# A change to a kernel

A Trainium2 kernel in raw Bass. Each change is traced through the code before it is run; then its result is given, and at the end why.

## The inputs

From the reference program:

~~~python
kernel_name = 'mk_macaron_d2_jaxref_r8_700f4f'
~~~

The reference program's inputs, by name, type and shape:

~~~text
L0_attn_x: float32 [4, 1024, 128]
L0_attn_weight: float32 [2048, 128]
L0_ffn_router_w: float32 [128, 64]
L0_ffn_shared_gate_w: float32 [128, 64]
L0_ffn_shared_up_w: float32 [128, 64]
L0_ffn_shared_down_w: float32 [64, 128]
L0_ffn_expert_gate_k: float32 [64, 128, 64]
L0_ffn_expert_up_k: float32 [64, 128, 64]
L0_ffn_expert_down_k: float32 [64, 64, 128]
L1_attn_Wq: float32 [128, 128]
L1_attn_Wk: float32 [128, 128]
L1_attn_Wv: float32 [128, 128]
L1_attn_gate_W: float32 [128, 128]
L1_attn_gate_b: float32 [128]
L1_attn_p_W: float32 [128, 128]
L1_attn_p_b: float32 [128]
L1_attn_clock_W: float32 [128, 1]
L1_attn_clock_b: float32 [1]
L1_attn_out_W: float32 [128, 128]
L1_attn_out_b: float32 [128]
L1_attn_ln1_g: float32 [128]
L1_attn_ln1_b: float32 [128]
L1_attn_ln2_g: float32 [128]
L1_attn_ln2_b: float32 [128]
L1_attn_mlp_W1: float32 [128, 512]
L1_attn_mlp_b1: float32 [512]
L1_attn_mlp_W2: float32 [512, 128]
L1_attn_mlp_b2: float32 [128]
L1_ffn_wf: float32 [128, 128]
L1_ffn_uf: float32 [128, 128]
L1_ffn_bf: float32 [128]
L1_ffn_wi: float32 [128, 128]
L1_ffn_ui: float32 [128, 128]
L1_ffn_bi: float32 [128]
L1_ffn_wc: float32 [128, 128]
L1_ffn_uc: float32 [128, 128]
L1_ffn_bc: float32 [128]
L1_ffn_wo: float32 [128, 128]
L1_ffn_uo: float32 [128, 128]
L1_ffn_bo: float32 [128]
L1_ffn_in_c: float32 [128]
~~~

## The kernel

This version passes the check below. Parts that the changes do not touch are left out, as marked.

~~~python
import math
from contextlib import ExitStack
import concourse.bass as bass
from concourse import mybir
from concourse.alu_op_type import AluOpType as ALU
F32 = mybir.dt.float32
F32R = mybir.dt.float32r
ACT = mybir.ActivationFunctionType
ds = bass.ds
P = 128
BATCH, T = 4, 1024
TOKENS = BATCH * T
BANK = 512
CHUNKS = TOKENS // BANK
HALVES = T // BANK
# ... lines 16 to 23 left out
HEADS, HEAD = 16, 8
QUAD = 4
TILES = T // P
def sb_in(ctx, nc):
    def sb(name, shape, dt=F32):
        return ctx.enter_context(nc.sbuf_tensor(name, shape, dt))
# ... lines 30 to 32 left out
    def sem(name):
        handles.append(nc.alloc_semaphore(name=f"{tag}_{name}"))
        return handles[-1]
# ... lines 36 to 40 left out
def after(eng, sem, count):
    if isinstance(count, int) and count <= 0:
        return
    eng.wait_ge(sem, count)
def wait_apart(eng, sem, count, passed):
    eng.wait_ge(sem, count)
    eng.sem_inc(passed, 1)
def f(ap):
    return ap.bitcast(F32)
# ... lines 50 to 57 left out
def product(pe, out, w, x, first=True, last=True):
    (w_hi, w_lo), (x_hi, x_lo) = w, x
    pe.matmul(out, w_lo, x_hi, start=first, stop=False, skip_group_check=True)
    pe.matmul(out, w_hi, x_lo, start=False, stop=False, skip_group_check=True)
    return pe.matmul(out, w_hi, x_hi, start=False, stop=last, skip_group_check=True)
def load_constants(nc, loads, exact):
    with ExitStack() as ctx:
        sem = sems_in(ctx, nc, "constants")
# ... lines 66 to 85 left out
    sb = sb_in(ctx, nc)
# ... lines 87 to 90 left out
def layernorm(nc, tag, psum, consts, x, n_hi, n_lo, affine=None, keep=None,
              splits=(), loads=(), copies=None, x_dram=None):
    inv, eps, identity, row_pick = consts["inv"], consts["eps"], consts["identity"], consts["row_pick"]
    PARTS_OF_CHUNK = BANK // P
    COLUMNS = TOKENS // P
    RING = 4
    MEAN, SCALE, VARIANCE, TURNED = 0, 2, 6, 7
    VECTOR_LOWS = (2, 5, 7)
    with ExitStack() as ctx:
        sb, sem = sb_in(ctx, nc), sems_in(ctx, nc, tag)
# ... lines 101 to 104 left out
        inverse_rows = sb(f"{tag}_inverse_rows", [2 * COLUMNS, P], F32R)
        normal = sb(f"{tag}_normal", [P, RING, BANK])
        mean_ready, centered_ready, squares_ready = sem("mean"), sem("centered"), sem("squares")
        variance_ready, deviation_ready, inverse_ready, turned = sem("variance"), sem("deviation"), sem("inverse"), sem("turned")
        rows_high, rows_ready, scale_ready, scaled_ready = sem("rows_high"), sem("rows"), sem("scale"), sem("scaled")
        normal_ready = scaled_ready if affine is None else sem("normal")
        high_ready = sem("high")
# ... lines 112 to 225 left out
def route_and_share(nc, tag, psum, consts, router, weights, n_hi, n_lo, mask, x):
    identity = consts["identity"]
    gate, up, down = weights
    with ExitStack() as ctx:
        sb, sem = sb_in(ctx, nc), sems_in(ctx, nc, tag)
# ... lines 231 to 242 left out
        rest_ready, chosen_ready, total_ready, inverse_ready = sem("rest"), sem("chosen"), sem("total"), sem("inverse")
        routed_ready, routed_turned, mask_high, mask_ready = sem("routed"), sem("routed_turned"), sem("mask_high"), sem("mask")
        up_ready, share_ready, silu_ready, hidden_ready = sem("up"), sem("share"), sem("silu"), sem("hidden")
        high_ready, low_ready, down_ready, added = sem("high"), sem("low"), sem("down"), sem("added")
        passed = sem("passed")
        LOGITS, MASK, TURNED, GATE, UP = 0, 1, 2, 4, 6
        DOWN = GATE
        def tokens(c):
            return ds(c * BANK, BANK)
        with nc.Block() as block:
# ... lines 253 to 266 left out
                def step(c, j, last):
                    if not last:
                        logits(c + 1, 1 - j)
                    after(pe, added, c - 1)
                    product(pe, psum[:, GATE + j, :], gate, (n_hi[:, tokens(c)], n_lo[:, tokens(c)]))
                    product(pe, psum[:, UP + j, :], up, (n_hi[:, tokens(c)], n_lo[:, tokens(c)])).then_inc(up_ready, 1)
                    if not last:
                        turn_affinity(c + 1, 1 - j)
                    if not (isinstance(c, int) and c == 0):
                        down_product(c - 1, 1 - j)
                    after(pe, mask_ready, c)
                    pe.wait_ge(routed_ready, c * 4 + 4)
                    for q in range(4):
                        turn = pe.transpose(psum[:, MASK, q * P:(q + 1) * P],
                                            routed[:, j, q, :, :].rearrange("p a e -> p (a e)"), identity)
                    turn.then_inc(routed_turned, 1)
# ... lines 283 to 292 left out
                def step(c, j, last):
                    if not last:
                        affinities(c + 1, 1 - j)
                    act.wait_ge(up_ready, c + 1)
                    after(act, silu_ready, c - 1)
                    act.activation(share[:, j, :], psum[:, GATE + j, :], ACT.Sigmoid).then_inc(share_ready, 1)
                    act.wait_ge(hidden_ready, c + 1)
                    after(act, down_ready, c - 1)
                    act.copy(hi[:, j, :], hidden[:, j, :]).then_inc(high_ready, 1)
# ... lines 302 to 304 left out
            def _(dve):
# ... lines 306 to 338 left out
                def step(c, j, last):
                    pick(c, j)
                    if not (isinstance(c, int) and c == 0):
                        leave(c - 1, 1 - j)
                    dve.wait_ge(share_ready, c + 1)
                    dve.scalar_tensor_tensor(out=silu[:, j, :], in0=share[:, j, :], scalar=0.25,
                                             in1=psum[:, GATE + j, :], op0=ALU.mult,
                                             op1=ALU.mult).then_inc(silu_ready, 1)
                    dve.wait_ge(silu_ready, c + 1)
                    after(dve, low_ready, c - 1)
                    dve.tensor_tensor(hidden[:, j, :], silu[:, j, :], psum[:, UP + j, :],
                                      ALU.mult).then_inc(hidden_ready, 1)
# ... lines 351 to 355 left out
            def _(pool):
                def step(c, j, last):
                    pool.wait_ge(high_ready, c + 1)
                    pool.tensor_tensor(lo[:, j, :], hidden[:, j, :], f(hi[:, j, :]), ALU.subtract).then_inc(low_ready, 1)
                each_chunk(pool, step)
def experts(nc, tag, psum, consts, dram, w_hi, w_lo, n_hi, n_lo, mask, x):
    gate_dram, up_dram, down_dram = dram
    PER = CHUNKS * GROUP
    GATE, UP, SPREAD, DOWN = 0, 2, 4, 6
    with ExitStack() as ctx:
        sb, sem = sb_in(ctx, nc), sems_in(ctx, nc, tag)
# ... lines 367 to 377 left out
        down_done, added, passed = sem("down"), sem("added"), sem("passed")
# ... lines 379 to 391 left out
        with nc.Block() as block:
            @block.sync
            def _(sp):
                def load(k, parity, source_group):
                    splits = k * (2 * PARTS) + PARTS * (parity - 1)
                    if isinstance(splits, int):
                        after(sp, low_split, splits)
                    else:
                        wait_apart(sp, low_split, splits, passed)
                    for m, source in enumerate((gate_dram, up_dram, down_dram)):
                        sp.dma_start(raw[:, parity, m, :],
                                     source[:, ds(source_group * COLS, COLS)]).then_inc(loaded[parity], 16)
# ... lines 404 to 410 left out
            def _(pe):
                def down(k, parity, pair, j, p):
# ... lines 413 to 416 left out
                    bank = DOWN + ((j + 1) % 2 if chunk_before else j)
# ... lines 418 to 420 left out
                    if pm == 0:
                        count = (k * (2 * CHUNKS) + pair * 2) + (parity * CHUNKS + j - chunk_before - 1)
# ... lines 423 to 448 left out
            def _(act):
                def high(n, p):
                    act.wait_ge(hidden_ready, n + 1)
                    after(act, down_done, n - (GROUP - 1))
                    act.copy(hi[:, p, :], hidden[:, p % 2, :]).then_inc(high_ready, 1)
                def body(k, parity, pair):
                    for j in range(2):
                        for p in range(GROUP):
# ... lines 457 to 460 left out
                            if not isinstance(n, int) or n > 0:
                                high(n - 1, (p - 1) % GROUP)
                walk(act, body)
                high(GROUPS * PER - 1, GROUP - 1)
            @block.vector
            def _(dve):
                def pick_group(group, at):
                    dve.tensor_copy(pick[:, at, :].rearrange("p (a b) -> p a b", b=HIDDEN),
                                    consts["expert_rows"][:, ds(group * (2 * GROUP), 2 * GROUP)].unsqueeze(2)
                                    .to_broadcast([P, 2 * GROUP, HIDDEN])).then_inc(picked, 1)
                def add(k, parity, pair, j):
                    chunks = (k * (2 * CHUNKS) + pair * 2) + (parity * CHUNKS + j)
                    if isinstance(chunks, int) and chunks <= 0:
                        return
                    tokens = ds(pair * (2 * BANK) + (j - 1) * BANK, BANK)
                    if j == 0 and isinstance(pair, int):
                        tokens = slice(TOKENS - BANK, TOKENS)
                    dve.wait_ge(down_done, chunks * GROUP)
                    dve.tensor_tensor(x[:, tokens], x[:, tokens], psum[:, DOWN + (j + 1) % 2, :],
                                      ALU.add).then_inc(added, 1)
                def body(k, parity, pair):
                    if isinstance(pair, int):
                        after(dve, mask_spread, k * (2 * PER) + parity * PER)
                        pick_group(k * 2 + (parity + 1), 1 - parity)
                    for j in range(2):
                        for p in range(GROUP):
# ... lines 487 to 496 left out
                            if p == 0 and j == 0 and not isinstance(pair, int):
                                dve.wait_ge(loaded[1 - parity], next_group_loads(k, parity))
                                after(dve, down_done, k * (2 * PER) + parity * PER)
                                dve.tensor_copy(w_hi[:, 1 - parity, ds(pair - 1, 1), :],
                                                raw[:, 1 - parity, ds(pair - 1, 1), :]).then_inc(high_split, 1)
                        add(k, parity, pair, j)
# ... lines 503 to 505 left out
                add(GROUPS // 2, 0, 0, 0)
                dve.wait_ge(added, GROUPS * CHUNKS)
            @block.gpsimd
            def _(pool):
                def body(k, parity, pair):
                    for j in range(2):
                        for p in range(GROUP):
                            n = unit(k, parity, pair, j, p)
                            pool.wait_ge(high_ready, n + 1)
                            pool.tensor_tensor(lo[:, p, :], hidden[:, p % 2, :], f(hi[:, p, :]),
                                               ALU.subtract).then_inc(low_ready, 1)
                            if p == 0 and j == 1 and not isinstance(pair, int):
                                pool.wait_ge(high_split, k * (2 * PARTS) + pair + PARTS * (parity + 1))
                                pool.tensor_tensor(w_lo[:, 1 - parity, ds(pair - 1, 1), :],
                                                   raw[:, 1 - parity, ds(pair - 1, 1), :],
                                                   f(w_hi[:, 1 - parity, ds(pair - 1, 1), :]),
                                                   ALU.subtract).then_inc(low_split, 1)
                pool.sem_inc(low_split, PARTS)
                walk(pool, body)
def moe_layer(nc, tag, psum, consts, dram, x, x_dram=None):
    with ExitStack() as ctx:
        sb = sb_in(ctx, nc)
        n_hi, n_lo = sb(f"{tag}_n_hi", [P, TOKENS], F32R), sb(f"{tag}_n_lo", [P, TOKENS], F32R)
        mask = sb(f"{tag}_mask", [P, TOKENS], F32R)
        w_hi = sb(f"{tag}_w_hi", [P, 2, PARTS, COLS], F32R)
        w_lo = sb(f"{tag}_w_lo", [P, 2, PARTS, COLS], F32R)
        with ExitStack() as small:
            names = ("router", "shared_gate", "shared_up", "shared_down")
            parts, splits = matrices(nc, small, tag, dram, names)
            first_group = [(dram[name][:, 0:COLS], w_hi[:, 0, m, :], w_lo[:, 0, m, :])
                           for m, name in enumerate(("gate", "up", "down"))]
            layernorm(nc, f"{tag}_norm", psum, consts, x, n_hi[:, :], n_lo[:, :], splits=splits + first_group,
                      x_dram=x_dram)
            route_and_share(nc, f"{tag}_route", psum, consts, parts["router"], [parts[name] for name in names[1:]],
# ... lines 540 to 546 stand in the diff
        w_hi, w_lo = sb(f"{tag}_w_hi", [P, HEADS * P], F32R), sb(f"{tag}_w_lo", [P, HEADS * P], F32R)
        row_pick = consts["row_pick"]
        high_dram = nc.dram_tensor(f"{tag}_high", (P, TOKENS), F32, kind="Internal").ap()
        low_dram = nc.dram_tensor(f"{tag}_low", (P, TOKENS), F32, kind="Internal").ap()
        with ExitStack() as first:
            sb_first = sb_in(first, nc)
            n_hi, n_lo = sb_first(f"{tag}_n_hi", [P, TOKENS], F32R), sb_first(f"{tag}_n_lo", [P, TOKENS], F32R)
            layernorm(nc, f"{tag}_norm", psum, consts, x, n_hi[:, :], n_lo[:, :],
                      splits=[(dram["head_w"], w_hi[:, :], w_lo[:, :])], copies=(high_dram, low_dram))
        left = sb(f"{tag}_left", [P, 2, T], F32R)
        right = sb(f"{tag}_right", [P, 2, T], F32R)
        row_hi, row_lo = sb(f"{tag}_row_hi", [P, 2, T], F32R), sb(f"{tag}_row_lo", [P, 2, T], F32R)
# ... lines 559 to 581 stand in the diff
                for parity in range(2):
                    for j in range(QUAD):
                        for s in range(TILES):
                            step(it, parity, j, s)
            two_quads(0)
            with eng.Fori(1, ITERATIONS) as it:
                two_quads(it)
        def head(it, parity, j):
            return it * (2 * QUAD) + (parity * QUAD + j)
        def number(it, parity, j, s):
# ... lines 592 to 638 stand in the diff
                        last = product(pe, psum[:, bank, (v % 2) * 2 * P:(v % 2 + 1) * 2 * P],
# ... lines 640 to 678 stand in the diff
                        after(pe, scale_ready, (h - 1) * HALVES)
                        if isinstance(h, int):
                            pe.wait_ge(inverse_ready, h)
                        else:
# ... lines 683 to 703 stand in the diff
                def value_high(slot, i, count, pairs_done, bank=VALUES):
                    act.wait_ge(v_done, count)
                    after(act, out_done, pairs_done)
                    act.copy(v_hi[:, slot, 2 * i:2 * i + 2, :, :].rearrange("p a b c -> p (a b c)"),
                             psum[:, bank, :]).then_inc(v_high, 1)
                def step(it, parity, j, s, tail=False):
# ... lines 710 to 735 stand in the diff
                    dve.wait_ge(v_high, count)
                    at = v_lo[:, slot, 2 * i:2 * i + 2, :, :].rearrange("p a b c -> p (a b c)")
                    high = v_hi[:, slot, 2 * i:2 * i + 2, :, :].rearrange("p a b c -> p (a b c)")
                    dve.tensor_tensor(at, psum[:, bank, :], f(high), ALU.subtract).then_inc(v_low, 1)
                def step(it, parity, j, s, tail=False):
                    n = number(it, parity, j, s)
# ... lines 742 to 796 stand in the diff
                        for half in range(HALVES):
# ... lines 798 to 805 stand in the diff
    with ExitStack() as ctx:
        sb, sem = sb_in(ctx, nc), sems_in(ctx, nc, tag)
        n_hi, n_lo = sb(f"{tag}_n_hi", [P, TOKENS], F32R), sb(f"{tag}_n_lo", [P, TOKENS], F32R)
        w, splits = matrices(nc, ctx, tag, dram, ("wf", "uf", "wi", "ui", "wc", "uc", "wo", "uo"))
        layernorm(nc, f"{tag}_norm", psum, consts, x, n_hi[:, :], n_lo[:, :], splits=splits)
        gates = sb(f"{tag}_gates", [P, HALVES, 3, BANK])
        kept = sb(f"{tag}_kept", [P, HALVES, BANK])
        new = sb(f"{tag}_new", [P, HALVES, BANK])
        cell = sb(f"{tag}_cell", [P, HALVES, BANK])
        c_hi, c_lo = sb(f"{tag}_c_hi", [P, HALVES, BANK], F32R), sb(f"{tag}_c_lo", [P, HALVES, BANK], F32R)
        h = sb(f"{tag}_h", [P, HALVES, BANK])
        sums_ready, gates_ready, kept_ready, new_ready = sem("sums"), sem("gates"), sem("kept"), sem("new")
        cell_ready, high_ready, low_ready = sem("cell"), sem("high"), sem("low")
        out_ready, h_ready, added = sem("out"), sem("h"), sem("added")
        stored = sem("stored")
        OUT = 6
        with nc.Block() as block:
            @block.sync
            def _(sp):
                if out is not None:
                    for n in range(BATCH * HALVES):
                        at = slice(n * BANK, (n + 1) * BANK)
                        sp.wait_ge(added, n + 1)
                        sp.dma_start(out[:, at], x[:, at]).then_inc(stored, 16)
                    sp.wait_ge(stored, 16 * BATCH * HALVES)
            @block.tensor
            def _(pe):
                GATES = (("wf", "uf"), ("wi", "ui"), ("wc", "uc"))
                def from_input(t):
                    for half in range(HALVES):
                        at = ds(t * T + half * BANK, BANK)
                        after(pe, gates_ready, t * (3 * HALVES) + (half - 1) * 3)
                        for gate, (wn, _) in enumerate(GATES):
                            product(pe, psum[:, half * 3 + gate, :], w[wn], (n_hi[:, at], n_lo[:, at]), last=False)
                def from_cell(t):
                    for half in range(HALVES):
                        pe.wait_ge(low_ready, t * HALVES + half + 1)
                        for gate, (_, un) in enumerate(GATES):
                            product(pe, psum[:, half * 3 + gate, :], w[un], (c_hi[:, half, :], c_lo[:, half, :]),
                                    first=False).then_inc(sums_ready, 1)
                from_input(0)
                with pe.Fori(0, BATCH - 1) as t:
                    from_cell(t)
                    from_input(t + 1)
                from_cell(BATCH - 1)
                for n in range(BATCH * HALVES):
                    half, bank, at = n % HALVES, OUT + n % 2, slice(n * BANK, (n + 1) * BANK)
                    after(pe, h_ready, n - 1)
                    product(pe, psum[:, bank, :], w["wo"], (n_hi[:, at], n_lo[:, at]), last=False)
                    if n < HALVES:
                        pe.wait_ge(low_ready, BATCH * HALVES + half + 1)
                    product(pe, psum[:, bank, :], w["uo"], (c_hi[:, half, :], c_lo[:, half, :]),
                            first=False).then_inc(out_ready, 1)
            @block.scalar
            def _(act):
                act.wait_ge(cell_ready, HALVES)
                for half in range(HALVES):
                    act.copy(c_hi[:, half, :], cell[:, half, :]).then_inc(high_ready, 1)
                with act.Fori(0, BATCH) as t:
                    for half in range(HALVES):
                        for gate, (func, bias) in enumerate(((ACT.Sigmoid, "bf"), (ACT.Sigmoid, "bi"), (ACT.Tanh, "bc"))):
                            act.wait_ge(sums_ready, t * (3 * HALVES) + half * 3 + gate + 1)
                            act.activation(gates[:, half, gate, :], psum[:, half * 3 + gate, :], func,
                                           bias=columns[bias]).then_inc(gates_ready, 1)
                    for half in range(HALVES):
                        act.wait_ge(cell_ready, t * HALVES + HALVES + half + 1)
                        act.copy(c_hi[:, half, :], cell[:, half, :]).then_inc(high_ready, 1)
                for n in range(BATCH * HALVES):
                    act.wait_ge(out_ready, n + 1)
                    after(act, added, n - 1)
                    act.activation(h[:, n % 2, :], psum[:, OUT + n % 2, :], ACT.Tanh, bias=columns["bo"]).then_inc(h_ready, 1)
            @block.vector
            def _(dve):
                for half in range(HALVES):
                    dve.tensor_copy(cell[:, half, :], columns["in_c"].to_broadcast([P, BANK])).then_inc(cell_ready, 1)
                for half in range(HALVES):
                    dve.wait_ge(high_ready, half + 1)
                    dve.tensor_tensor(c_lo[:, half, :], cell[:, half, :], f(c_hi[:, half, :]), ALU.subtract).then_inc(low_ready, 1)
                with dve.Fori(0, BATCH) as t:
                    for half in range(HALVES):
# ... lines 886 to 891 left out
                        dve.tensor_tensor(cell[:, half, :], kept[:, half, :], new[:, half, :], ALU.add).then_inc(cell_ready, 1)
                    for half in range(HALVES):
                        dve.wait_ge(high_ready, t * HALVES + HALVES + half + 1)
                        dve.tensor_tensor(c_lo[:, half, :], cell[:, half, :], f(c_hi[:, half, :]), ALU.subtract).then_inc(low_ready, 1)
                for n in range(BATCH * HALVES):
                    at = slice(n * BANK, (n + 1) * BANK)
                    dve.wait_ge(h_ready, n + 1)
                    dve.scalar_tensor_tensor(out=x[:, at], in0=h[:, n % 2, :], scalar=0.5, in1=x[:, at],
                                             op0=ALU.mult, op1=ALU.add).then_inc(added, 1)
                dve.wait_ge(added, BATCH * HALVES)
def decayed_attention(nc, tag, psum, consts, w, tables, xn, residual):
    columns, inv, causal, ones = consts["columns"], consts["inv"], consts["causal"], consts["ones"]
    (n_hi, n_lo), (cosines, sines) = xn, tables
    with ExitStack() as ctx:
        sb, sem = sb_in(ctx, nc), sems_in(ctx, nc, tag)
# ... lines 907 to 915 left out
        e_hi, e_lo = sb(f"{tag}_e_hi", [P, 3, T], F32R), sb(f"{tag}_e_lo", [P, 3, T], F32R)
# ... lines 917 to 919 left out
        rows_loaded, sp_passed = sem("rows_loaded"), sem("sp_passed")
# ... lines 921 to 927 left out
        v_high, v_low = sem("v_high"), sem("v_low")
        GATE, CLOCK, LOGIT, QUERY = 0, 2, 4, 6
        VALUES = LOGIT
# ... lines 931 to 933 left out
        scores_done, masked, exp_done, e_high, e_low = sem("scores"), sem("masked"), sem("exp"), sem("e_high"), sem("e_low")
        out_done, inverse_ready, out_ready, added = sem("out_done"), sem("inverse"), sem("out"), sem("added")
        SCORES, OUT, SUMS = 0, 4, 6
# ... lines 937 to 944 left out
        def rows(eng, prepare, attend):
# ... lines 946 to 950 left out
        with nc.Block() as block:
            @block.sync
            def _(sp):
                def load(b):
                    sp.dma_start(f(row_hi[:, :]), f(n_hi[:, ds(b * T, T)])).then_inc(rows_loaded, 16)
                    sp.dma_start(f(row_lo[:, :]), f(n_lo[:, ds(b * T, T)])).then_inc(rows_loaded, 16)
# ... lines 957 to 961 left out
            def _(pe):
                def project(b, name, base):
                    for half in range(HALVES):
                        at = ds(b * T + half * BANK, BANK)
                        last = product(pe, psum[:, base + half, :], w[name], (n_hi[:, at], n_lo[:, at]))
                    last.then_inc(products[name], 1)
                def square(b, name):
                    pe.wait_ge(side[name]["square"], b + 1)
                    for half in range(HALVES):
                        last = pe.matmul(psum[:, banks[name][2] + half, :], inv,
# ... lines 972 to 978 left out
                def attend(b):
# ... lines 980 to 995 left out
                    for s in range(TILES):
                        at = slice(s * P, (s + 1) * P)
                        last = product(pe, psum[:, VALUES + s // 4, (s % 4) * P:(s % 4 + 1) * P],
# ... lines 999 to 1001 left out
                    for s in range(TILES + LATE):
                        if s < TILES:
                            at = slice(s * P, (s + 1) * P)
                            if s >= 2:
                                pe.wait_ge(exp_done, b * TILES + (s - 1))
                            for half, first, end in segments(s):
                                queries = slice(half * BANK + first, half * BANK + end)
                                last = product(pe, psum[:, SCORES + 2 * (s % 2) + half, first:end],
                                               (k[0][:, at], k[1][:, at]), (q[0][:, queries], q[1][:, queries]))
                            last.then_inc(scores_done, 1)
                        if s >= LATE:
                            p = s - LATE
                            at = slice(p * P, (p + 1) * P)
# ... lines 1015 to 1051 left out
                        act.copy(target[0][:, :], tile[f"{name}_rotated"]).then_inc(side[name]["high"], 1)
# ... lines 1053 to 1188 left out
        sb, sem = sb_in(ctx, nc), sems_in(ctx, nc, tag)
# ... lines 1190 to 1205 left out
                def step(c, j, last):
                    if not last:
                        up(c + 1, 1 - j)
                    pe.wait_ge(gelu_ready, c * W + W)
                    for m in range(W):
                        cols = slice(m * P, (m + 1) * P)
                        pe.wait_ge(low_ready, c * W + (m + 1))
                        product(pe, psum[:, j * W, :], (w["w2"][0][:, cols], w["w2"][1][:, cols]),
                                (g_hi[:, j, m, :], g_lo[:, j, m, :]), first=m == 0, last=m == W - 1).then_inc(down_ready, 1)
# ... lines 1215 to 1218 left out
                def step(c, j, last):
                    for m in range(W):
                        act.wait_ge(up_ready, c * W + (m + 1))
                        after(act, low_ready, (c - 2) * W + (m + 1))
                        after(act, down_ready, (c - 2) * W + (m + 1))
                        act.activation(g[:, j, m, :], psum[:, j * W + m, :], ACT.Gelu,
                                       bias=columns[f"b1_{m}"]).then_inc(gelu_ready, 1)
                        act.wait_ge(gelu_ready, c * W + (m + 1))
                        act.copy(g_hi[:, j, m, :], g[:, j, m, :]).then_inc(high_ready, 1)
# ... lines 1228 to 1237 left out
                def step(c, j, last):
                    if not (isinstance(c, int) and c == 0):
                        leave(c - 1, 1 - j)
                    for m in range(W):
                        dve.wait_ge(high_ready, c * W + (m + 1))
                        dve.tensor_tensor(g_lo[:, j, m, :], g[:, j, m, :], f(g_hi[:, j, m, :]), ALU.subtract).then_inc(low_ready, 1)
# ... lines 1244 to 1248 left out
        sem = sems_in(ctx, nc, tag)
# ... lines 1250 to 1264 left out
        sb = sb_in(ctx, nc)
# ... lines 1266 to 1289 left out
        sb = sb_in(ctx, nc)
        psum = ctx.enter_context(nc.psum_tensor("psum", [P, 8, BANK], F32))
# ... lines 1292 to 1376 left out
~~~

## The check

Each version is built for the chip and then run in the instruction-level simulator with its race detector on. The run must end, and the outputs must be finite and agree with the reference within bounds. A version can fail by a data race, a semaphore race, a deadlock, NaN or inf, wrong values, a read of memory that it has not written, or a refusal by the build. The simulator fills memory that was never written with NaN and refuses most reads of bytes that still belong to an earlier tile. The race detector takes semaphore waits and drains, with what follows from them, as order. Queue order serves between TensorE's matmuls and transposes, except in the row-tile case below; on another engine it does not order a compute instruction's write after an earlier compute instruction's read, whatever the distance. It also counts as data races, when nothing orders them, two engines on one PSUM bank and 32-partition quadrant, reads included; two matmuls from different row tiles of one tiling mode into one bank and quadrant; and two Pool instructions in which different Q7 cores both read or both write the same 16 partitions, the cores being counted from each operand's start partition. A wait on an engine's compute instruction covers its earlier compute instructions. Most reads of SBUF or PSUM bytes last written under another tensor's name are refused, padding included.

## Change 1, to the kernel above

~~~diff
--- before.py
+++ after.py
@@ -540,7 +540,7 @@
                             n_hi, n_lo, mask, x)
         experts(nc, f"{tag}_experts", psum, consts, [dram[name] for name in ("gate", "up", "down")],
                 w_hi, w_lo, n_hi, n_lo, mask, x)
-TRAIL = 5
+TRAIL = 6
 def head_attention(nc, tag, psum, consts, dram, x):
     with ExitStack() as ctx:
         sb, sem = sb_in(ctx, nc), sems_in(ctx, nc, tag)
@@ -559,23 +559,23 @@
         v_hi, v_lo = sb(f"{tag}_v_hi", [P, 2, TILES, 2, P], F32R), sb(f"{tag}_v_lo", [P, 2, TILES, 2, P], F32R)
         e = sb(f"{tag}_e", [P, 4, T])
         e_hi, e_lo = sb(f"{tag}_e_hi", [P, TILES, T], F32R), sb(f"{tag}_e_lo", [P, TILES, T], F32R)
-        half_sums = sb(f"{tag}_half_sums", [P, 2, HALVES, TILES])
-        sums = sb(f"{tag}_sums", [P, TILES])
+        sums = sb(f"{tag}_sums", [P, 2, TILES])
         inverse = sb(f"{tag}_inverse", [P, 2, 32])
         inverse_rows = sb(f"{tag}_inverse_rows", [2 * 32, P], F32R)
         scale = sb(f"{tag}_scale", [P, HALVES, BANK])
         scaled = sb(f"{tag}_scaled", [P, HALVES, BANK])
-        SCORES, OUT, ROWS, VALUES = 0, 2, 6, 7
-        quads_loaded = [sem("quads_even"), sem("quads_odd")]
+        SCORES, OUT, ROWS, VALUES = 0, 4, 6, 7
+        zeroed, heads_loaded = sem("zeroed"), [sem("heads_even"), sem("heads_odd")]
         rows_loaded = [sem("rows_even"), sem("rows_odd")]
-        scores_done, exp_done, e_high, low_even, low_odd = (
-            sem("scores"), sem("exp"), sem("e_high"), sem("low_even"), sem("low_odd"))
+        scores_done, exp_done, dve_high, act_high, low = (
+            sem("scores"), sem("exp"), sem("dve_high"), sem("act_high"), sem("low"))
         out_done, v_done, v_high, v_low = sem("out"), sem("v"), sem("v_high"), sem("v_low")
         inverse_ready, turned, rows_high, rows_ready = sem("inverse"), sem("turned"), sem("rows_high"), sem("rows")
         spread_done, scale_ready, scaled_ready, added = sem("spread"), sem("scale"), sem("scaled"), sem("added")
-        passed, pe_passed, pool_passed, inverse_clear, sums_ready = sem("passed"), sem("pe_passed"), sem("pool_passed"), sem("inverse_clear"), sem("sums")
-        QUAD_LOADS, ROW_LOADS = 8 * QUAD, 2
-        VALUE_STEPS = (5, 7)
+        pe_passed, pool_passed, inverse_clear = sem("pe_passed"), sem("pool_passed"), sem("inverse_clear")
+        HEAD_LOADS, ROW_LOADS = 8, 2
+        VALUE_STEPS = (0, 6)
+        ACT_HIGH = (0, 3, 7)
         ITERATIONS = BATCH * HEADS // (2 * QUAD)
         def walk(eng, step):
             def two_quads(it):
@@ -592,47 +592,39 @@
             return it * (2 * QUAD * TILES) + ((parity * QUAD + j) * TILES + s)
         def none_before(it, parity, j):
             return isinstance(it, int) and it == 0 and parity == 0 and j == 0
-        def low_sem(s):
-            return low_odd if s % 2 else low_even
-        def low_count(it, parity, j, s):
-            return it * (QUAD * TILES) + ((parity * QUAD + j) * TILES + s) // 2 + 1
+        def highs(it, parity, j, s):
+            whole = it * (2 * QUAD) + (parity * QUAD + j)
+            by_act = sum(i in ACT_HIGH for i in range(s + 1))
+            return whole * len(ACT_HIGH) + by_act, whole * (TILES - len(ACT_HIGH)) + (s + 1 - by_act)
         def piece(it, parity, j, s):
             return it * 16 + (parity * 8 + j * 2 + (s == VALUE_STEPS[1])) + 5
         with nc.Block() as block:
             @block.sync
             def _(sp):
-                def load_rows(it, parity):
-                    at = ds((it // 2) * T, T)
+                def load_rows(quad):
+                    parity, at = quad % 2, slice(quad // 4 * T, (quad // 4 + 1) * T)
                     sp.dma_start(f(row_hi[:, parity, :]), high_dram[:, at]).then_inc(rows_loaded[parity], 16)
                     sp.dma_start(f(row_lo[:, parity, :]), low_dram[:, at]).then_inc(rows_loaded[parity], 16)
-                def free(it, parity):
-                    count = it * (2 * QUAD * TILES * HALVES) + (parity - 1) * (QUAD * TILES * HALVES)
-                    if isinstance(count, int):
-                        after(sp, scores_done, count)
-                    else:
-                        wait_apart(sp, scores_done, count, passed)
-                def load(it, parity):
-                    free(it, parity)
-                    load_rows(it, parity)
-                    at = ds((it // 2) * T, T)
-                    for j in range(QUAD):
-                        dims = ds((it % 2) * (2 * QUAD * HEAD) + (parity * QUAD + j) * HEAD, HEAD)
-                        high, low = high_dram[dims, at], low_dram[dims, at]
-                        for tile, sources in ((left, (high, low, high, low)), (right, (high, low, low, high))):
-                            for i, source in enumerate(sources):
-                                start = 32 * j + i * HEAD
-                                sp.dma_start(f(tile[start:start + HEAD, parity, :]), source).then_inc(quads_loaded[parity], 16)
-                for parity in range(2):
-                    load(0, parity)
-                with sp.Fori(1, ITERATIONS) as it:
-                    for parity in range(2):
-                        load(it, parity)
-                free(ITERATIONS, 0)
-                load_rows(0, 0)
+                def load_head(h):
+                    at = slice(h // HEADS * T, (h // HEADS + 1) * T)
+                    dims = slice(h % HEADS * HEAD, (h % HEADS + 1) * HEAD)
+                    high, low_part = high_dram[dims, at], low_dram[dims, at]
+                    for tile, sources in ((left, (high, low_part, high, low_part)), (right, (high, low_part, low_part, high))):
+                        for i, source in enumerate(sources):
+                            sp.dma_start(f(tile[i * HEAD:(i + 1) * HEAD, h % 2, :]), source).then_inc(heads_loaded[h % 2], 16)
+                load_rows(0)
+                sp.wait_ge(zeroed, 2)
+                load_head(0)
+                load_head(1)
+                for h in range(BATCH * HEADS):
+                    if h % QUAD == 0:
+                        load_rows((h // QUAD + 1) % (BATCH * HEADS // QUAD))
+                    sp.wait_ge(scores_done, (h + 1) * TILES)
+                    if h + 2 < BATCH * HEADS:
+                        load_head(h + 2)
             @block.tensor
             def _(pe):
-                def values(it, parity, jp, piece_count, i, bank=VALUES, before=1):
-                    after(pe, v_low, piece_count - before)
+                def values(it, parity, jp, i, bank):
                     cols = ds((it % 2) * (2 * QUAD * P) + (parity * QUAD + jp * 2) * P, 2 * P)
                     for v in (2 * i, 2 * i + 1):
                         tile = slice(v * P, (v + 1) * P)
@@ -640,39 +632,46 @@
                                        (row_hi[:, parity, tile], row_lo[:, parity, tile]),
                                        (w_hi[:, cols], w_lo[:, cols]))
                     last.then_inc(v_done, 1)
+                def next_values(it, parity, j, s):
+                    next_it = it + 1 if parity == 1 and j >= 2 else it
+                    next_parity = (parity + (j >= 2)) % 2
+                    if s == VALUE_STEPS[0]:
+                        if j == 2:
+                            pe.wait_ge(rows_loaded[next_parity], next_it * (16 * ROW_LOADS) + 16 * ROW_LOADS)
+                    else:
+                        after(pe, scale_ready, head(it, parity, j) * HALVES)
+                    pe.wait_ge(v_low, piece(it, parity, j, s) - 1)
+                    values(next_it, next_parity, (j // 2 + 1) % 2, (j % 2) * 2 + VALUE_STEPS.index(s), VALUES)
                 def step(it, parity, j, s, tail=False):
                     n = number(it, parity, j, s)
                     h = head(it, parity, j)
                     started = not (isinstance(n, int) and n < TRAIL) and not (tail and s >= TRAIL)
                     ps, pj = (s - TRAIL) % TILES, (j - (s < TRAIL)) % QUAD
-                    if not tail and j == 0 and s == 0:
-                        pe.wait_ge(quads_loaded[parity], it * (16 * QUAD_LOADS) + 16 * QUAD_LOADS)
-                    for half in range(HALVES):
-                        at = slice(half * BANK, (half + 1) * BANK)
-                        if not tail:
-                            rows = slice(32 * j, 32 * j + 32)
-                            after(pe, exp_done, n * HALVES + (half - 1))
-                            pe.matmul(psum[:, SCORES + half, :], left[rows, parity, s * P:(s + 1) * P],
-                                      right[rows, parity, at], start=True, stop=True).then_inc(scores_done, 1)
-                        if started:
-                            if half == 0:
-                                if ps == 0:
-                                    after(pe, scaled_ready, (h - 1) * HALVES)
-                                    if j % 2 == 0:
-                                        pe.wait_ge(v_low, piece(it, parity, j, 0) - 1)
-                                pe.wait_ge(low_sem(ps), low_count(it, parity, j, s - TRAIL))
-                            v = (slice(None), (pj // 2) % 2, ps, pj % 2, slice(None))
-                            last = product(pe, psum[:, OUT + HALVES * (pj % 2) + half, :], (v_hi[v], v_lo[v]),
+                    if not tail:
+                        if s == 0:
+                            pe.wait_ge(heads_loaded[j % 2], it * (16 * HEAD_LOADS * QUAD)
+                                       + 16 * HEAD_LOADS * (parity * 2 + j // 2 + 1))
+                        after(pe, exp_done, n - 1)
+                        for half in range(HALVES):
+                            last = pe.matmul(psum[:, SCORES + 2 * (s % 2) + half, :], left[:, j % 2, s * P:(s + 1) * P],
+                                             right[:, j % 2, half * BANK:(half + 1) * BANK], start=True, stop=True)
+                        last.then_inc(scores_done, 1)
+                        if s == VALUE_STEPS[1]:
+                            next_values(it, parity, j, s)
+                    if started:
+                        if ps == 0 and j % 2 == 0:
+                            pe.wait_ge(v_low, piece(it, parity, j, 0) - 1)
+                        pe.wait_ge(low, n - TRAIL + 1)
+                        v = (slice(None), (pj // 2) % 2, ps, pj % 2, slice(None))
+                        for half in range(HALVES):
+                            at = slice(half * BANK, (half + 1) * BANK)
+                            if ps == 0:
+                                after(pe, scaled_ready, (h - 1) * HALVES + half + 1)
+                            last = product(pe, psum[:, OUT + half, :], (v_hi[v], v_lo[v]),
                                            (e_hi[:, ps, at], e_lo[:, ps, at]), first=ps == 0, last=ps == TILES - 1)
-                    if started:
                         last.then_inc(out_done, 1)
-                    if not tail and s in VALUE_STEPS:
-                        next_it = it + 1 if parity == 1 and j >= 2 else it
-                        next_parity = (parity + (j >= 2)) % 2
-                        if s == VALUE_STEPS[0] and j == 2:
-                            pe.wait_ge(rows_loaded[next_parity], next_it * (16 * ROW_LOADS) + 16 * ROW_LOADS)
-                        values(next_it, next_parity, (j // 2 + 1) % 2, piece(it, parity, j, s),
-                               (j % 2) * 2 + VALUE_STEPS.index(s))
+                    if not tail and s == VALUE_STEPS[0]:
+                        next_values(it, parity, j, s)
                     if none_before(it, parity, j):
                         return
                     if s == 1:
@@ -683,21 +682,21 @@
                             wait_apart(pe, inverse_ready, h, pe_passed)
                         pe.transpose(psum[0:64, ROWS, 0:P], inverse[:, :, :].rearrange("p a b -> p (a b)"),
                                      consts["identity"]).then_inc(turned, 1)
-                    if s in (3, 5):
-                        half = (s - 3) // 2
+                    if s == 3:
                         pe.wait_ge(rows_ready, h)
-                        if half:
-                            pe.wait_ge(scale_ready, (h - 1) * HALVES + 1)
-                        for q in range(4):
-                            tile = half * 4 + q
-                            last = pe.matmul(psum[:, ROWS, q * P:(q + 1) * P], row_pick(tile),
-                                             inverse_rows[:, :], start=q == 0, stop=q == 3, skip_group_check=True)
-                        last.then_inc(spread_done, 1)
+                        for half in range(HALVES):
+                            if half:
+                                pe.wait_ge(v_low, piece(it, parity, j, VALUE_STEPS[0]) - tail)
+                            for q in range(4):
+                                last = pe.matmul(psum[:, ROWS + half, q * P:(q + 1) * P], row_pick(half * 4 + q),
+                                                 inverse_rows[:, :], start=q == 0, stop=q == 3, skip_group_check=True)
+                            last.then_inc(spread_done, 1)
                 pe.wait_ge(rows_loaded[0], 16 * ROW_LOADS)
                 for i in range(4):
-                    values(0, 0, 0, i + 1, i, bank=VALUES - i % 2, before=2)
+                    after(pe, v_low, i - 1)
+                    values(0, 0, 0, i, VALUES - i % 2)
                 walk(pe, step)
-                for s in range(6):
+                for s in range(TRAIL):
                     step(ITERATIONS, 0, 0, s, tail=True)
             @block.scalar
             def _(act):
@@ -710,26 +709,28 @@
                     n = number(it, parity, j, s)
                     h = head(it, parity, j)
                     if not tail:
+                        act.wait_ge(scores_done, n + 1)
+                        after(act, low, n - 3)
+                        wide = psum[:, SCORES + 2 * (s % 2):SCORES + 2 * (s % 2) + 2, :].rearrange("p a b -> p (a b)")
+                        act.activation(e[:, s % 4, :], wide, ACT.Exp, scale=HEAD ** -0.5,
+                                       accum_out=sums[:, j % 2, s:s + 1]).then_inc(exp_done, 1)
+                        if s in ACT_HIGH:
+                            act.wait_ge(exp_done, n + 1)
+                            after(act, out_done, n - (TILES - 1))
+                            act.copy(e_hi[:, s, :], e[:, s % 4, :]).then_inc(act_high, 1)
+                        if s in VALUE_STEPS:
+                            i = (j % 2) * 2 + VALUE_STEPS.index(s)
+                            value_high((j // 2 + 1) % 2, i, piece(it, parity, j, s),
+                                       (h - 1) * TILES + (0 if j % 2 else 2 * i + 2))
+                    if s == 4 and not none_before(it, parity, j):
                         for half in range(HALVES):
-                            act.wait_ge(scores_done, n * HALVES + (half + 1))
-                            if half == 0:
-                                after(act, low_sem(s), low_count(it, parity, j, s) - 2)
-                            act.activation(e[:, s % 4, half * BANK:(half + 1) * BANK], psum[:, SCORES + half, :],
-                                           ACT.Exp, scale=HEAD ** -0.5,
-                                           accum_out=half_sums[:, j % 2, half, s:s + 1]).then_inc(exp_done, 1)
-                    if s in VALUE_STEPS and not tail:
-                        value_high((j // 2 + 1) % 2, (j % 2) * 2 + VALUE_STEPS.index(s), piece(it, parity, j, s),
-                                   it * (2 * QUAD * TILES) + (parity * QUAD + (j // 2) * 2) * TILES)
-                    if s in (4, 6) and not none_before(it, parity, j):
-                        half = (s - 4) // 2
-                        act.wait_ge(spread_done, (h - 1) * HALVES + (half + 1))
-                        after(act, scaled_ready, (h - 2) * HALVES + (half + 1))
-                        act.copy(scale[:, half, :], psum[:, ROWS, :]).then_inc(scale_ready, 1)
+                            act.wait_ge(spread_done, (h - 1) * HALVES + (half + 1))
+                            after(act, scaled_ready, (h - 2) * HALVES + (half + 1))
+                            act.copy(scale[:, half, :], psum[:, ROWS + half, :]).then_inc(scale_ready, 1)
                 for i in range(4):
                     value_high(0, i, i + 1, 0, bank=VALUES - i % 2)
                 walk(act, step)
-                for s in (4, 6):
-                    step(ITERATIONS, 0, 0, s, tail=True)
+                step(ITERATIONS, 0, 0, 4, tail=True)
             @block.vector
             def _(dve):
                 def value_low(slot, i, count, bank=VALUES):
@@ -742,55 +743,49 @@
                     h = head(it, parity, j)
                     before = not none_before(it, parity, j)
                     if s == 0 and before:
-                        dve.wait_ge(exp_done, n * HALVES)
+                        dve.wait_ge(exp_done, n)
                         after(dve, turned, h - 1)
-                        dve.tensor_tensor(sums[:, :], half_sums[:, (j - 1) % 2, 0, :], half_sums[:, (j - 1) % 2, 1, :],
-                                          ALU.add).then_inc(sums_ready, 1)
-                        dve.wait_ge(sums_ready, h)
                         dve.reciprocal(inverse[:, :, 0:TILES],
-                                       sums[:, :].unsqueeze(1).to_broadcast([P, 2, TILES])).then_inc(inverse_ready, 1)
+                                       sums[:, (j - 1) % 2, :].unsqueeze(1).to_broadcast([P, 2, TILES])).then_inc(inverse_ready, 1)
                     if not tail:
-                        dve.wait_ge(exp_done, n * HALVES + HALVES)
-                        after(dve, out_done, n - (TILES - 1))
-                        dve.tensor_copy(e_hi[:, s, :], e[:, s % 4, :]).then_inc(e_high, 1)
-                        if s % 2:
-                            dve.wait_ge(e_high, n + 1)
-                            dve.tensor_tensor(e_lo[:, s, :], e[:, s % 4, :], f(e_hi[:, s, :]),
-                                              ALU.subtract).then_inc(low_odd, 1)
-                    if s == 2 and before:
+                        high_act, high_dve = highs(it, parity, j, s)
+                        if s in ACT_HIGH:
+                            dve.wait_ge(act_high, high_act)
+                        else:
+                            dve.wait_ge(exp_done, n + 1)
+                            after(dve, out_done, n - (TILES - 1))
+                            dve.tensor_copy(e_hi[:, s, :], e[:, s % 4, :]).then_inc(dve_high, 1)
+                            dve.wait_ge(dve_high, high_dve)
+                        dve.tensor_tensor(e_lo[:, s, :], e[:, s % 4, :], f(e_hi[:, s, :]), ALU.subtract).then_inc(low, 1)
+                        if s in VALUE_STEPS:
+                            value_low((j // 2 + 1) % 2, (j % 2) * 2 + VALUE_STEPS.index(s), piece(it, parity, j, s))
+                    if s == 1 and before:
                         dve.wait_ge(turned, h)
                         after(dve, spread_done, (h - 1) * HALVES)
                         dve.tensor_copy(inverse_rows[:, :], psum[0:64, ROWS, 0:P]).then_inc(rows_high, 1)
                         dve.wait_ge(rows_high, h)
                         dve.tensor_tensor(inverse_rows[32:64, :], psum[32:64, ROWS, 0:P], f(inverse_rows[32:64, :]),
                                           ALU.subtract).then_inc(rows_ready, 1)
-                    if s in VALUE_STEPS and not tail:
-                        value_low((j // 2 + 1) % 2, (j % 2) * 2 + VALUE_STEPS.index(s), piece(it, parity, j, s))
-                    if s == 6 and before:
+                    if s == 4 and before:
                         for half in range(HALVES):
                             dve.wait_ge(out_done, h * TILES)
                             dve.wait_ge(scale_ready, (h - 1) * HALVES + half + 1)
                             after(dve, added, (h - 2) * HALVES + half + 1)
-                            dve.tensor_tensor(scaled[:, half, :], scale[:, half, :],
-                                              psum[:, OUT + HALVES * ((j - 1) % 2) + half, :],
+                            dve.tensor_tensor(scaled[:, half, :], scale[:, half, :], psum[:, OUT + half, :],
                                               ALU.mult).then_inc(scaled_ready, 1)
                 dve.memset(inverse[:, :, :], 0.0).then_inc(inverse_clear, 1)
+                dve.memset(f(left[:, :, :]), 0.0).then_inc(zeroed, 1)
                 dve.wait_ge(inverse_clear, 1)
                 for i in range(4):
                     value_low(0, i, i + 1, bank=VALUES - i % 2)
                 walk(dve, step)
-                for s in (0, 2, 6):
+                for s in (0, 1, 4):
                     step(ITERATIONS, 0, 0, s, tail=True)
             @block.gpsimd
             def _(pool):
                 def step(it, parity, j, s, tail=False):
-                    n = number(it, parity, j, s)
                     h = head(it, parity, j)
-                    if s % 2 == 0 and not tail:
-                        pool.wait_ge(e_high, n + 1)
-                        pool.tensor_tensor(e_lo[:, s, :], e[:, s % 4, :], f(e_hi[:, s, :]),
-                                           ALU.subtract).then_inc(low_even, 1)
-                    if s == 7 and not none_before(it, parity, j):
+                    if s == 5 and not none_before(it, parity, j):
                         row = it // 2
                         if parity == 0 and j == 0:
                             row = (it - 1) // 2
@@ -798,8 +793,9 @@
                             at = ds(row * T + half * BANK, BANK)
                             wait_apart(pool, scaled_ready, (h - 1) * HALVES + half + 1, pool_passed)
                             pool.tensor_tensor(x[:, at], x[:, at], scaled[:, half, :], ALU.add).then_inc(added, 1)
+                pool.memset(f(right[:, :, :]), 0.0).then_inc(zeroed, 1)
                 walk(pool, step)
-                step(ITERATIONS, 0, 0, 7, tail=True)
+                step(ITERATIONS, 0, 0, 5, tail=True)
                 pool.wait_ge(added, BATCH * HEADS * HALVES)
 def recurrent_layer(nc, tag, psum, consts, dram, x, out=None):
     columns = consts["columns"]
~~~

### Trace

1. The hunks, in order.
- `TRAIL` goes from 5 to 6.
- `half_sums` goes and `sums` becomes [P, 2, 8]. The PSUM map becomes SCORES 0-3, OUT 4-5, ROWS 6 and VALUES 7. Semaphores `zeroed`, `heads_loaded`, `dve_high`, `act_high` and `low` replace older ones. `VALUE_STEPS` is (0, 6) and `ACT_HIGH` is (0, 3, 7).
- `highs` replaces `low_sem` and `low_count`.
- SP loads head by head into `left`/`right` partitions 0-31, slot h % 2, in an unrolled loop.
- PE uses 128-row score matmuls, `next_values`, one OUT pair, and a spread into banks 6 and 7.
- ACT does one 1024-wide exp, some `e_hi` copies, and both scale halves at s=4.
- DVE does every `e_lo`, the reciprocal straight from `sums`, `inverse_rows` at s=1, `scaled` at s=4, and a memset of `left`.
- Pool loses `e_lo`, memsets `right`, and adds at s=5.

2. Are partitions 32-127 of `left` and `right` written before the full-height matmul reads them? DVE memsets all of `left` and Pool all of `right`, each incrementing `zeroed`. SP runs `sp.wait_ge(zeroed, 2)` before `load_head(0)`, and PE waits for `heads_loaded`. The chain orders memset, DMA and matmul. The extra rows contribute 0 times 0, and the 32 live rows keep the old hi/lo pairing.

3. Head load counts. Each head brings 8 DMAs, so 128. Head 0 waits `heads_loaded[0]` at 128. For it=3, parity=1, j=2 (h=30) the wait is 3*512 + 128*4 = 2048, and heads 0, 2, ..., 30 are 16 loads, 2048. Head 63 waits 7*512 + 128*4 = 4096, which is 32 loads. `load_head(h + 2)` follows `scores_done` at (h+1)*8, so the slot has no reader left and PE has passed its earlier wait. No later load can fill an earlier count.

4. Rows. At h=4q SP loads quad q+1, over the parity slot of quad q-1. The last values of quad q-1 are issued at its j=1, s=6. SP has already waited for all scores through head 4q-1, which PE issues later and completes in order. PE's wait at j=2 is 32 for quad 1, 64 for quad 2, and 8*32+32 = 288 at the end. Parity 0 gets eight quads plus the wrapped one, 9*32 = 288. This one balances.

5. Score banks. Tile n writes banks 2*(s%2) and the next after `exp_done` n-1, so exp n-2 is done. ACT waits `scores_done` n+1, whose increment is on the later of the two matmuls. One ACT read over two banks is allowed: the Trainium skill's advanced engine page says one instruction can read multiple PSUM banks.

6. Is the ring slot `e[:, s % 4]` free? Exp n waits `low` n-3, the subtract of tile n-4. That subtract follows either DVE's own copy or `act_high`, so both readers are covered. `sums[:, j % 2, 0]` at head h was last read by the reciprocal at DVE step s=0 of head h-1. `low` at 8h-3 names a later DVE instruction, and a wait covers earlier ones.

7. Split high parts. `highs` gives 3h plus the ACT tiles so far: h=0, s=0 gives (1, 0), s=1 gives (1, 1), s=7 gives (3, 5), and h=1, s=0 gives (4, 5). Both counters match their increments. ACT's copy waits `exp_done` n+1 for its own exp, which is needed on the same engine, and `out_done` n-7, tile n-8. DVE writes `e_lo` on an ACT tile without its own `out_done` wait. `act_high` carries it, since ACT waited first.

8. OUT banks are no longer doubled; can head h overwrite head h-1? Head h's ps=0 product is at s=6 and waits `scaled_ready` at (h-1)*2+half+1. For h=1 that is 1 and 2, DVE's reads of banks 4 and 5 for head 0. DVE reads at its s=4 after `out_done` h*8, which PE reaches at s=5. PE's s=5 needs only exp of s=3 and `low` for tile 8h-1, so DVE blocking at s=4 closes no cycle.

9. Bank 7 serves values and the second spread half. Head 1: the values at s=0 wait `v_low` 6 and yield piece 7. At s=3 the second half waits `v_low` 7, so ACT and DVE have both read the bank. At s=6 the values wait `scale_ready` 2, both of ACT's copies, and `v_low` 7. The next s=0 is behind that wait. In the tail, piece is 133 minus 1, 132, and increments total 4+128 = 132.

10. Bank 6. Prologue values 1 and 3 use it; PE's s=0 wait for `v_low` 4 clears it before the first transpose at h=1. Later transposes at s=1 follow the s=6 `scale_ready` wait of the previous head. The spread waits `rows_ready` h, after both DVE reads.

11. V slots. At even j, i is 0 or 1 and ACT waits `out_done` (h-1)*8+2i+2: for h=2, 10 and 12, exactly tiles 0-1 and 0-3 of head 1, the slot's last user. At odd j it waits (h-1)*8, all of head h-2. DVE's low part follows `v_high`. PE's first use, at s=6 of even j, waits for `v_low` piece-1: h=2 gives 8, the pieces of heads 0 and 1 plus the prologue.

12. Can the s=0 values step jam? DVE waits `v_high`, ACT waits `v_done`, and PE at s=0 needs `exp_done` n-1 and `low` n-5, both earlier. ACT's `out_done` need, (h-1)*8+2, is met at PE's previous s=7. At s=6 PE waits `scale_ready` 2h from ACT's s=4, which rests on PE's s=3 and DVE's s=1. ACT at s=7 needs `low` 8h+4, tile s=3. No cycle appears.

13. Tail. PE runs s=0..5, tiles 506-511, pj=3. DVE runs 0, 1, 4; ACT 4; Pool 5. Pool's repeated add to `x` is ordered through `added`, DVE and `scaled_ready`. DVE's reuse of `scaled` waits `added` (h-2)*2+half+1.

14. Build. `passed` has no remaining use in the printed part of this function, and SBUF barely changes. `piece(...) - tail` subtracts a bool from a register expression; a Python bool is an int, though the Trainium skill does not say how the builder takes it. Register pressure cannot be totalled from the print.

15. Weighing: no fault was found. The riskiest new access is the spread into bank 7, closed by `pe.wait_ge(v_low, piece(it, parity, j, VALUE_STEPS[0]) - tail)` on one side and `after(pe, scale_ready, head(it, parity, j) * HALVES)` on the other. The forecast is a pass, with a small remainder for the builder.

Verdict before the run: it passes the check (chance of passing: 86 in 100).

### Result

The version passed the check. It also gave the right result on a Trainium2 chip.

## Why change 1 passed

A near version failed with a data race:

~~~text
PsumBankConflict: PSUM bank conflict (core 0): PE WRITE(psum) and the earlier DVE READ(psum) both use PSUM bank 7, partitions 0-31, and nothing orders them: the earlier instruction is DVE instruction #847 and engine PE is only synchronized with DVE instructions through #846.
Prior Instruction I-8007 : DVE TensorTensor wait:S[heads_v_high]>=5 out=[dt.float32r@heads_v_lo_set+2048:[[4096, 128], [1, 512]]] in=[dt.float32@psum_set+3584:[[4096, 128], [1, 512]], dt.float32@heads_v_hi_set+2048:[[4096, 128], [1, 512]]] op=AluOpType.subtract  update:S[heads_v_low]++1
[cut]
~~~

From that version to this one:

~~~diff
--- before.py
+++ after.py
@@ -639,7 +639,7 @@
                         if j == 2:
                             pe.wait_ge(rows_loaded[next_parity], next_it * (16 * ROW_LOADS) + 16 * ROW_LOADS)
-                        pe.wait_ge(v_low, piece(it, parity, j, s) - 1)
                     else:
                         after(pe, scale_ready, head(it, parity, j) * HALVES)
+                    pe.wait_ge(v_low, piece(it, parity, j, s) - 1)
                     values(next_it, next_parity, (j // 2 + 1) % 2, (j % 2) * 2 + VALUE_STEPS.index(s), VALUES)
                 def step(it, parity, j, s, tail=False):
~~~

The easiest place to break is PSUM bank 7, which one values product after another reuses. The change removes `after(pe, v_low, piece_count - before)` from `values`. In the main walk its replacement is `pe.wait_ge(v_low, piece(it, parity, j, s) - 1)` in `next_values`, and here it serves both value steps.

In head 0 the s=0 product is piece 5, and DVE's subtract reads bank 7 for it. The s=6 product is piece 6 and waits for `v_low` 5, that read's increment.

The near version kept the wait only at s=0. At s=6 of head 0, `after(pe, scale_ready, ...)` has count 0 and emits nothing. The message's DVE read fits piece 5: it waits `heads_v_high` >= 5, 3584/512 is bank 7, and `v_lo` offset 2048 is slot 1. PE's instruction is not printed, but is likely the s=6 product.

PE had `exp_done` 5 by then, and that exp waited for `low` 1. This is likely DVE #846, just before the unordered #847.

The message gives the deciding rule: nothing orders the two engines on one bank and partitions 0-31. The Trainium skill's PSUM page makes such an overlap a hardware error. Bank 7's other user, the second spread half, has its own `v_low` wait and is released through `scale_ready`.

The trace in hindsight. The forecast was right. Step 9 decided it: for head 1 it gives `v_low` 6 before piece 7 and `v_low` 7 before the s=6 product, piece 8, which recounts correctly. That s=6 wait is the one the near version lacks. Step 9 ran head 1 and not head 0, where the `scale_ready` wait vanishes and `v_low` stands alone. Step 15 called the spread into bank 7 the riskiest access and quoted its separate `v_low` wait; the near run broke a neighbouring one. The pass settles step 14's doubts: the builder takes `- tail` with a bool, and the registers suffice. No step leaned on a left-out line.

To carry over. When a change moves a PSUM bank's release wait out of a shared helper into its callers, check each branch for that wait, and check the first trip, where a guarded wait such as `after(..., 0)` emits nothing.
